# Moving the diagonal-score and attention-output PSUM copies from ScalarE to VectorE in the last two attention groups

A Trainium2 kernel in raw Bass, reviewed for correctness before it was run.

## The reference

~~~python
import numpy as np
import jax
import jax.numpy as jnp
def _softmax(x, axis=-1):
    return jax.nn.softmax(x, axis=axis)
def _gelu(x):
    return jax.nn.gelu(x, approximate=True)
def _silu(x):
    return jax.nn.silu(x)
def _sigmoid(x):
    return jax.nn.sigmoid(x)
def _layernorm(x, axis=-1, eps=1e-05):
    m = jnp.mean(x, axis=axis, keepdims=True)
    v = jnp.var(x, axis=axis, keepdims=True)
    return (x - m) / jnp.sqrt(v + eps)
def _scatter_add(tgt, idx, src, axis=0):
    return tgt.at[idx].add(src)
def _segment_sum(src, seg, n):
    return jax.ops.segment_sum(src, seg, n)
kernel_name = 'mk_macaron_d1_jaxref_r4_7a5e9a'
def setup_inputs(seed: int=0):
    np.random.seed(seed)
    _w = jnp.asarray
    def _L0_attn_setup():
        import jax, jax.numpy as jnp
        import numpy as np
        DIM = 256
        NUM_HEADS = 16
        DIM_HEAD = DIM // NUM_HEADS
        def _softmax(logits, axis=-1):
            logits = logits - jnp.max(logits, axis=axis, keepdims=True)
            e = jnp.exp(logits)
            return e / jnp.sum(e, axis=axis, keepdims=True)
        key = jax.random.key(seed)
        kx, kq, kk, kv, ko = jax.random.split(key, 5)
        s = 1.0 / np.sqrt(DIM)
        return {'x': jax.random.normal(kx, (4, 512, DIM), dtype=jnp.float32), 'Wq': jax.random.uniform(kq, (DIM, DIM), jnp.float32, -s, s), 'Wk': jax.random.uniform(kk, (DIM, DIM), jnp.float32, -s, s), 'Wv': jax.random.uniform(kv, (DIM, DIM), jnp.float32, -s, s), 'Wo': jax.random.uniform(ko, (DIM, DIM), jnp.float32, -s, s)}
    _L0_attn_in = _L0_attn_setup()
    def _L0_ffn_setup():
        import jax, jax.numpy as jnp
        import numpy as np
        BLOCK = 16
        _GRID = jnp.array([0.0, 0.5, 1.0, 1.5, 2.0, 3.0, 4.0, 6.0], dtype=jnp.float32)
        _MID = jnp.array([0.25, 0.75, 1.25, 1.75, 2.5, 3.5, 5.0], dtype=jnp.float32)
        def fp4_quant_dequant(x):
            shape = x.shape
            xb = x.reshape(shape[:-1] + (shape[-1] // BLOCK, BLOCK))
            scale = jnp.max(jnp.abs(xb), axis=-1, keepdims=True) / 6.0
            scale = jnp.maximum(scale, jnp.float32(1e-12))
            xn = xb / scale
            idx = jnp.searchsorted(_MID, jnp.abs(xn))
            q = _GRID[idx] * jnp.sign(xn) * scale
            return q.reshape(shape)
        def fp4_linear(x, w):
            xq = fp4_quant_dequant(x)
            wq = fp4_quant_dequant(w)
            return jnp.einsum('bsk,nk->bsn', xq, wq)
        key = jax.random.key(seed)
        k1, k2, k3, k4 = jax.random.split(key, 4)
        H, I = (256, 704)
        x = jax.random.normal(k1, (4, 1024, H), dtype=jnp.float32)
        w_gate = jax.random.normal(k2, (I, H), dtype=jnp.float32) * 0.02
        w_up = jax.random.normal(k3, (I, H), dtype=jnp.float32) * 0.02
        w_down = jax.random.normal(k4, (H, I), dtype=jnp.float32) * 0.02
        return {'x': x, 'w_gate': w_gate, 'w_up': w_up, 'w_down': w_down}
    _L0_ffn_in = _L0_ffn_setup()
    _d = {'L0_attn_x': _L0_attn_in['x'], 'L0_attn_Wq': _L0_attn_in['Wq'], 'L0_attn_Wk': _L0_attn_in['Wk'], 'L0_attn_Wv': _L0_attn_in['Wv'], 'L0_attn_Wo': _L0_attn_in['Wo'], 'L0_ffn_w_gate': _L0_ffn_in['w_gate'], 'L0_ffn_w_up': _L0_ffn_in['w_up'], 'L0_ffn_w_down': _L0_ffn_in['w_down']}
    _x0 = _d['L0_attn_x']
    _d['L0_attn_x'] = jax.random.normal(jax.random.fold_in(jax.random.key(seed), 1), (8, 1024, 256), dtype=_x0.dtype)
    del _x0
    return _d
def reference(L0_attn_x, L0_attn_Wq, L0_attn_Wk, L0_attn_Wv, L0_attn_Wo, L0_ffn_w_gate, L0_ffn_w_up, L0_ffn_w_down):
    def _L0_attn_ref(x, Wq, Wk, Wv, Wo):
        import jax, jax.numpy as jnp
        import numpy as np
        DIM = 256
        NUM_HEADS = 16
        DIM_HEAD = DIM // NUM_HEADS
        def _softmax(logits, axis=-1):
            logits = logits - jnp.max(logits, axis=axis, keepdims=True)
            e = jnp.exp(logits)
            return e / jnp.sum(e, axis=axis, keepdims=True)
        B, T, D = x.shape
        H, Dh = (NUM_HEADS, DIM_HEAD)
        q = (x @ Wq.T).reshape(B, T, H, Dh).transpose(0, 2, 1, 3)
        k = (x @ Wk.T).reshape(B, T, H, Dh).transpose(0, 2, 1, 3)
        v = (x @ Wv.T).reshape(B, T, H, Dh).transpose(0, 2, 1, 3)
        scale = Dh ** (-0.5)
        logits = jnp.einsum('bhqd,bhkd->bhqk', q, k) * scale
        causal_mask = jnp.triu(jnp.ones((T, T), dtype=bool), k=1)
        neg = -jnp.finfo(logits.dtype).max
        logits = jnp.where(causal_mask, neg, logits)
        attn = _softmax(logits, axis=-1)
        out = jnp.einsum('bhqk,bhkd->bhqd', attn, v)
        out = out.transpose(0, 2, 1, 3).reshape(B, T, D)
        return out @ Wo.T
    def _L0_ffn_ref(x, w_gate, w_up, w_down):
        import jax, jax.numpy as jnp
        import numpy as np
        BLOCK = 16
        _GRID = jnp.array([0.0, 0.5, 1.0, 1.5, 2.0, 3.0, 4.0, 6.0], dtype=jnp.float32)
        _MID = jnp.array([0.25, 0.75, 1.25, 1.75, 2.5, 3.5, 5.0], dtype=jnp.float32)
        def fp4_quant_dequant(x):
            shape = x.shape
            xb = x.reshape(shape[:-1] + (shape[-1] // BLOCK, BLOCK))
            scale = jnp.max(jnp.abs(xb), axis=-1, keepdims=True) / 6.0
            scale = jnp.maximum(scale, jnp.float32(1e-12))
            xn = xb / scale
            idx = jnp.searchsorted(_MID, jnp.abs(xn))
            q = _GRID[idx] * jnp.sign(xn) * scale
            return q.reshape(shape)
        def fp4_linear(x, w):
            xq = fp4_quant_dequant(x)
            wq = fp4_quant_dequant(w)
            return jnp.einsum('bsk,nk->bsn', xq, wq)
        gate = fp4_linear(x, w_gate)
        y = fp4_linear(x, w_up)
        h = jax.nn.silu(gate) * y
        return fp4_linear(h, w_down)
    x = L0_attn_x
    x = x + 0.5 * _L0_ffn_ref(_layernorm(x, axis=-1), L0_ffn_w_gate, L0_ffn_w_up, L0_ffn_w_down)
    x = x + _L0_attn_ref(_layernorm(x, axis=-1), L0_attn_Wq, L0_attn_Wk, L0_attn_Wv, L0_attn_Wo)
    x = x + 0.5 * _L0_ffn_ref(_layernorm(x, axis=-1), L0_ffn_w_gate, L0_ffn_w_up, L0_ffn_w_down)
    return x
_drawn_inputs = setup_inputs
def setup_inputs(seed=0):
    import zlib
    import numpy as np
    out = dict(_drawn_inputs(seed))
    spreads = {}
    factors = {'L0_attn_Wq': 5.036, 'L0_attn_Wk': 4.892}
    for name, (base, spread) in spreads.items():
        noise = np.random.default_rng([zlib.crc32(name.encode()), seed]).standard_normal(out[name].shape)
        drawn = base * np.exp(spread * noise) if base else spread * noise
        out[name] = jnp.asarray(drawn.astype(out[name].dtype))
    for name, factor in factors.items():
        out[name] = (out[name] * factor).astype(out[name].dtype)
    return out
~~~

## The kernel before

This version passed the check below.

Parts that the change does not touch are left out, as marked.

~~~python
import numpy as np
import concourse.bass as bass
from concourse import mybir
from contextlib import ExitStack
F32 = mybir.dt.float32
BF16 = mybir.dt.bfloat16
F32R = mybir.dt.float32r
U32 = mybir.dt.uint32
ALU = mybir.AluOpType
ACT = mybir.ActivationFunctionType
AX = mybir.AxisListType
P = 128
BATCH, SEQ, DIM = 8, 1024, 256
HIDDEN = 704
HEADS, DH = 16, 16
ROWS = BATCH * SEQ
TILES = ROWS // P
SEQ_TILES = SEQ // P
KD = DIM // P
KH = -(-HIDDEN // P)
LAST_H = HIDDEN - (KH - 1) * P
BLK = 16
NB_D, NB_H = DIM // BLK, HIDDEN // BLK
EPS = 1e-5
CHUNK = 512
HALF_H = HIDDEN // 2
EXPONENT_BITS = 0x7F800000
HALF_MANTISSA = 0x00400000
MAGIC_SCALE = float(2 ** 22)
MAGIC_FLOOR = 1.5 * MAGIC_SCALE
TIE_DOWN = 1.0 + 2.0 ** -22
SCALE_MIN = 1e-12
GROUP = 4
GROUPS = HEADS // GROUP
STACK = 6 * DH
STACK_MAX = STACK + 2
VCOLS = DH + 1
VPAD = 32
RING = 4
MASKED = -1.0e30
# ... lines 41 to 48 left out
def build(nc, x_in, wq_in, wk_in, wv_in, wo_in, wg_in, wu_in, wd_in, y_out):
    V, S, G, T = nc.vector, nc.scalar, nc.gpsimd, nc.tensor
    top = ExitStack()
    with top:
        def sem(name):
            return top.enter_context(nc.semaphore(name))
        def sb(ctx, name, shape, dt):
            return ctx.enter_context(nc.sbuf_tensor(name, shape, dt))
        gu_ps = top.enter_context(nc.psum_tensor("gu_ps", [P, 3, CHUNK], F32))
        xd_ps = top.enter_context(nc.psum_tensor("xd_ps", [P, CHUNK], F32))
        hT_ps = top.enter_context(nc.psum_tensor("hT_ps", [P, 2, CHUNK], F32))
        av_ps = top.enter_context(nc.psum_tensor("av_ps", [P, 2, CHUNK], F32))
# ... lines 61 to 90 left out
        qk_parts = [nc.dram_tensor(f"{n}_parts", [3, DIM, ROWS], BF16, kind="Internal").ap() for n in "qk"]
        v_ones = nc.dram_tensor("v_ones", [BATCH, GROUPS, P, SEQ_TILES, GROUP * VCOLS], F32, kind="Internal").ap()
        max_rows = nc.dram_tensor("max_rows", [BATCH * GROUPS, 2, GROUP * SEQ], BF16, kind="Internal").ap()
        attn_cols = nc.dram_tensor("attn_cols", [DIM, ROWS], F32, kind="Internal").ap()
        o_all = nc.dram_tensor("o_all", [BATCH * GROUPS, 2, P, CHUNK], F32, kind="Internal").ap()
        o_rows, inverse_all = (nc.dram_tensor(n, [BATCH * GROUPS, 2 * GROUP, DH, CHUNK], F32, kind="Internal").ap()
                               for n in ("o_rows", "inverse_all"))
        sum_rows = nc.dram_tensor("sum_rows", [BATCH * GROUPS, 2, GROUP, CHUNK], F32, kind="Internal").ap()
        inverse_rows = nc.dram_tensor("inverse_rows", [BATCH * GROUPS, 2 * GROUP, CHUNK], F32, kind="Internal").ap()
# ... lines 100 to 107 left out
        WN = KH * DIM
        W_CHUNKS = WN // CHUNK
        PARTS_W = 9
# ... lines 111 to 116 left out
        def weight_prep(ctx):
            W_TILES = WN // DIM
# ... lines 119 to 161 left out
            QKV, GATE, UP, OUT, DOWN = range(3), range(3, 6), range(6, 9), 9, range(10, 13)
# ... lines 163 to 274 left out
            def tensor(pe, part):
# ... lines 276 to 323 left out
                if part == 8:
                    pe.wait_ge(w_lo, len(groups) + 1)
            def scalar(act, part):
                def magnitude(w, cs):
# ... lines 328 to 368 left out
                if part == "gate 0":
# ... lines 370 to 372 left out
                    for q in DOWN:
                        low(q)
                    act.wait_ge(w_lo, len(groups))
                    S.copy(wdT_last_hi[0:LAST_H, :], wdT_last[0:LAST_H, :].bitcast(F32)).then_inc(w_lo, 1)
            return {"sync": sync, "tensor": tensor, "scalar": scalar, "vector": vector, "gpsimd": gpsimd}
        out_sem = {n: sem(f"out_{n}") for n in "aT_hi aT_lo proj resid".split()}
        A_RING, AHEAD = 4, 6
        OUT_CHUNKS = ROWS // CHUNK
        OUT_FIRST = 6
        OUT_PARTS = 9
# ... lines 383 to 390 left out
        def output_projection(ctx, last_group):
            s = out_sem
            CT = CHUNK // P
# ... lines 394 to 477 left out
        def feed_forward(phase, store, begin=None, end=None, parts=0):
            base = phase * TILES
            s = ffn_sem
            BOTH = ("dscale", "nscale", "rec")
            with ExitStack() as ctx:
# ... lines 483 to 486 left out
                NB = NB_H + NB_D
                OF_H, OF_Z = slice(0, NB_H), slice(NB_H, NB)
# ... lines 489 to 510 left out
                GU_BANKS = [slice(a, min(a + CHUNK, 2 * HIDDEN)) for a in range(0, 2 * HIDDEN, CHUNK)]
# ... lines 512 to 515 left out
                def done(eng, name, i):
# ... lines 517 to 521 left out
                    eng.wait_ge(s[name], i + before)
                def early(i, first=1):
                    return isinstance(i, int) and first <= i <= 2
                def steps(name, eng, step, finish, each=None):
# ... lines 526 to 542 left out
                with nc.Block() as block:
                    @block.vector
                    def _(dve):
# ... lines 546 to 583 left out
                        def step(i, par):
# ... lines 585 to 637 left out
                            if ok(i + 6):
                                done(dve, "stats", i + 6)
                                done(dve, "shift", i + 5)
                            if ok(i + 2) and not (early(i, -2) and i == -2):
                                xT_low(i + 2, par)
                            if ok(i + 6):
                                V.bn_aggr(aggr[:], stats[:]).then_inc(s["aggr"], 1)
                        def other_batches(i):
# ... lines 646 to 648 left out
                            elif (i + AHEAD) % SEQ_TILES == 0:
                                dve.wait_ge(x_loaded[(i + AHEAD) // SEQ_TILES], 16)
                        steps("vector", dve, step, finish, other_batches if phase == 0 else None)
                    @block.gpsimd
                    def _(pool):
# ... lines 654 to 676 left out
                        def step(i, par):
                            if ok(i - 2) and not early(i - 1):
                                scaled(i - 2, par)
                            if ok(i + 2):
# ... lines 681 to 694 left out
                            if early(i):
                                scaled(i - 1, 1 - par)
                            if ok(i) or ok(i + 4):
                                of = slice(0 if ok(i) else NB_H, NB if ok(i + 4) else NB_H)
                                done(pool, "amax_z", i + 4)
                                done(pool, "amax_h", i)
                                done(pool, "rec", i - 1)
                                pool.nop(nofuse=True)
                                G.tensor_scalar(dscale[:, of], amax[:, of], TIE_DOWN / 6.0, SCALE_MIN * TIE_DOWN,
                                                ALU.mult, ALU.max).then_inc(s["dscale"], 1)
                            if ok(i + 5) and not early(i, 0):
                                shifted(i + 5)
                            if ok(i) or ok(i + 4):
                                done(pool, "hq", i - 2)
                                done(pool, "xq", i + 2)
                                pool.nop(nofuse=True)
                                G.tensor_scalar(nscale[:, par, of], amax[:, of], -1.0 / 6.0, -SCALE_MIN,
                                                ALU.mult, ALU.min).then_inc(s["nscale"], 1)
                            if ok(i + 4) and not early(i, 0):
                                over_scale_z(i, par)
                            if ok(i):
# ... lines 716 to 723 left out
                    def _(act):
# ... lines 725 to 742 left out
                        def step(i, par):
# ... lines 744 to 746 left out
                            if ok(i):
                                done(act, "h", i - 1)
                                done(act, "gate", i)
                                S.activation(silu[:], gate_ps, ACT.Silu).then_inc(s["silu"], 1)
                            if ok(i - 1) and not (phase == 0 and early(i) and i == 1):
                                done(act, "g_z", i + 2)
                                magnitude_h(i - 1, 1 - par)
                            if early(i, 2):
                                hT_high(0)
                            if ok(i + 3):
                                done(act, "g_h", i - 1 if early(i) else i - 2)
                                done(act, "g_z", i + 2)
                                done(act, "v_z", i + 3)
                                S.activation(av_z.bitcast(F32R), v_z[:, 1 - par, :], ACT.Abs,
                                             scale=MAGIC_SCALE).then_inc(s["av_z"], 1)
                            if phase == 0 and isinstance(i, int) and i == -3:
                                begin["scalar"](act, "first magnitudes")
                            if phase == 0 and isinstance(i, int) and i == 0:
                                begin["scalar"](act, "gate 0")
                            if early(i, -2) and i == -2:
                                xT_high(0, par)
                            if ok(i + 5):
                                done(act, "v_z", i + 3)
                                done(act, "shift", i + 5)
                                S.activation(z[:, 1 - par, :], x_tile(i + 5), ACT.Identity, bias=shift[:],
                                             scale=rstd[:]).then_inc(s["z"], 1)
                            if ok(i + 2) and not (early(i, -2) and i == -2):
                                done(act, "up", i)
                                xT_high(i + 2, par)
                            if ok(i - 2) and not early(i, 2):
                                hT_high(i - 2)
                        steps("scalar", act, step, finish)
                    @block.tensor
                    def _(pe):
# ... lines 781 to 800 left out
                        def finish():
                            done(pe, "resid", TILES - 4)
                            if not end:
                                keep_busy(pe, down_ps, wguT[0][:, 0, :], 16)
                            done(pe, "hT_lo", TILES - 3)
                            down_project(hT, down_ps)
                            turn_h(TILES - 2, hT_flat)
                            if end:
                                end["tensor"](pe, "turned")
                            else:
                                done(pe, "h", TILES - 1)
                                keep_busy(pe, gu_ps[:, 0, :], wguT[0][:, 0, :], 6)
# ... lines 813 to 857 left out
        att_sem = {n: sem(f"att_{n}") for n in
                   ("cleared smax masked reduced mx mT m_hi m_lo m_stored scoresA scoresB probsA probsB diag taken causal pv "
                    "o_sb o_sent sums o_packed inverse inverse_sent inverse_spread o_loaded ao filled").split()}
        stack_loaded = [sem(f"stack_loaded{r}") for r in range(RING)]
        values_loaded = [sem(f"values_loaded{r}") for r in range(RING)]
        max_loaded = [sem(f"max_loaded{r}") for r in range(RING)]
        ao_stored = sem("ao_stored")
        LOADS = 6 + 6
        PRODUCTS = [(part, n) for part, times in ((0, 3), (1, 2), (2, 1)) for n in range(times)]
        def fill_stacks(sp, b, g, slots):
# ... lines 868 to 872 left out
            for slot in slots:
                part, n = PRODUCTS[slot]
                sp.dma_start(qs[slot:STACK:len(PRODUCTS), :, :], q[part]).then_inc(stack_loaded[r], 16)
                sp.dma_start(ks[slot:STACK:len(PRODUCTS), :, :], k[n]).then_inc(stack_loaded[r], 16)
        def fill_values(sp, b, g):
            r = g % RING
# ... lines 879 to 881 left out
        def fill(sp, b, g):
            fill_stacks(sp, b, g, range(len(PRODUCTS)))
            fill_values(sp, b, g)
        qkv_sem = {n: sem(f"qkv_{n}") for n in
# ... lines 886 to 888 left out
        CT = CHUNK // P
        CHUNKS = ROWS // CHUNK
        FIRST_CHUNKS = 2
        RESTS = 3
# ... lines 893 to 910 left out
        def has_chunk(c):
            return not isinstance(c, int) or 0 <= c < CHUNKS
        def chunk_tile(c, t):
            return flat(xs[:, bass.ds(c * CT + t, 1), :])
# ... lines 915 to 994 left out
        def qkv_gpsimd(pool, c, par, turn):
# ... lines 996 to 1003 left out
            if c in STACK_ENDS_AT:
                qkv_part_done(pool, "lo", c, 3, 4)
                fill_ends(pool, *divmod(STACK_ENDS_AT.index(c), GROUP))
        def fill_ends(pool, r, h):
            G.memset(ring[r][1][STACK:STACK_MAX, h, :], -1.0).then_inc(att_sem["filled"], 1)
# ... lines 1009 to 1031 left out
        def qkv_tensor(pe, c, par, turn):
            s = qkv_sem
            qkv_done(pe, "zT_lo", c)
            qkv_project(pe, c, (0, 1) if c else (1,))
            if has_chunk(c + 1):
                qkv_transpose(pe, c + 1)
# ... lines 1038 to 1128 left out
        UNITS = []
# ... lines 1130 to 1134 left out
        NU = len(UNITS)
        several = [u for u in UNITS if u[1] > 1]
        single = [u for u in UNITS if u[1] == 1]
        SEVERAL_AT = (6, 13, 18, 23, 29, 35)
        UNITS = [(several if at in SEVERAL_AT else single).pop(0) for at in range(NU)]
# ... lines 1140 to 1155 left out
        def reduce_unit(dve, b, g, u, ps):
# ... lines 1157 to 1161 left out
            if c == t // 4:
                dve.nop(nofuse=True)
                for e in range(per):
                    last = V.tensor_tensor_reduce(
                        out=ps[:, e * w:(e + 1) * w], in0=ps[:, e * w:(e + 1) * w],
                        in1=mask_qk[:, CHUNK - w:CHUNK], scale=1.0, scalar=MASKED, op0=ALU.add, op1=ALU.max,
                        accum_out=part_max[:, h0 + e, t, c:c + 1])
            else:
                last = V.tensor_reduce(part_max[:, h0:h0 + per, t, c],
                                       ps[:, 0:per * w].rearrange("p (h w) -> p h w", h=per),
# ... lines 1172 to 1182 left out
        def m_hi(act, b, g, ps):
            n = b * GROUPS + g
            once(act, "mT", n, 1)
            if not (isinstance(n, int) and n == 0):
                act.wait_ge(att_sem["m_stored"], n * 16)
            S.copy(mT[:, 0, :], ps[0:GROUP * SEQ_TILES, 0:P]).then_inc(att_sem["m_hi"], 1)
# ... lines 1189 to 1203 left out
        EARLY = 19
        FIRST = ([("unit", 0, u) for u in range(NU)] + [("unit", 1, u) for u in range(6)] + [("turn_max", 0)]
                 + [("unit", 1, u) for u in range(6, EARLY)])
        TURN = FIRST.index(("turn_max", 0))
        FIRST_AT = 5
        HEAD_PLAN = {}
        for c in range(FIRST_AT, CHUNKS - 1):
            HEAD_PLAN.update({(c, "v1"): 1, (c, "v2"): 1, (c, "v3"): 1, (c + 1, "qk0"): 2})
        HEAD_PLAN.update({(CHUNKS - 1, "qk1"): 2, (CHUNKS - 1, "qk2"): 2, (CHUNKS - 1, "qk3"): 1, (CHUNKS - 1, "v1"): 1,
                          (CHUNKS - 1, "v2"): 1, (CHUNKS - 1, "v3"): 1})
        assert sum(HEAD_PLAN.values()) == len(FIRST)
        head_at, seen = {}, 0
        for where, count in HEAD_PLAN.items():
            head_at[where] = range(seen, seen + count)
            seen += count
        TURN_CHUNK, TURN_SLOT = next(where for where, es in head_at.items() if TURN in es)
        assert TURN_SLOT == "qk0" and TURN_CHUNK < CHUNKS - 1 and TURN == head_at[TURN_CHUNK, "qk0"][-1]
        STACK_ENDS_AT = range(2, 2 + 2 * GROUP)
        def head_bank(e):
            return gu_ps[:, e % 2, :]
        def head_bank_free(pe, e):
            kind, g, *which = FIRST[e]
            if kind == "unit":
                once(pe, "reduced", g * NU, which[0] + 1)
            else:
                once(pe, "m_lo", g, 1)
        def head_banks_free(pe, c):
# ... lines 1231 to 1233 left out
        def head_units(pe, c, where):
            for e in head_at.get((c, where), ()):
# ... lines 1236 to 1240 left out
                if kind == "turn_max":
                    turn_max(pe, 0, g, head_bank(e))
                else:
                    if which[0] == 0:
                        loaded(pe, 0, g)
# ... lines 1246 to 1304 left out
                    chunks(step)
            return {"vector": vector, "gpsimd": gpsimd, "tensor": tensor, "scalar": scalar, "sync": sync}
        def attention(projection):
            s = att_sem
            NG = BATCH * GROUPS
            STEPS = [[(0, 0)], [(0, 3), (0, 1)], [(0, 2)], [(1, 0)], [(1, 4)], [(1, 1)], [(1, 7), (1, 5)], [(1, 2)],
                     [(1, 6)], [(1, 3)]]
            NS = len(STEPS)
            HALF = 3
            def columns(j, t):
                return CHUNK - max(0, t - 4 * j) * P
            def pieces(i):
                at = 0
                for j, t in STEPS[i]:
                    yield j, t, at, columns(j, t)
                    at += columns(j, t)
            PER_ROW = 2 * GROUP * CHUNK // P
            widths = [sum(columns(j, t) for j, t in step) for step in STEPS]
            on_diag = [sum(t >= 4 * j for j, t in step) for step in STEPS]
            DIAG = [i for i in range(NS) if on_diag[i] and i != 1]
            DIVIDE_STEP = 2
            MAX_STEP = 5
            turned = list(range(MAX_STEP, NS)) + list(range(MAX_STEP))
            units_of, seen = {}, 0
            for i in turned:
                first = round(NU * seen / sum(widths))
                seen += widths[i]
                units_of[i] = [(2 if i >= MAX_STEP else 1, u) for u in range(first, round(NU * seen / sum(widths)))]
            assert EARLY == sum(len(units_of[i]) for i in range(MAX_STEP, NS))
            SLOTS = {0: (0, 0, 0, 0, 0), 1: (0, 1, 0, 0, 0), 2: (1, 0, 0, 1, 0), 3: (1, 0, 1, 0, 1), 4: (1, 1, 0, 1, 1),
                     5: (1, 1, 1, 1, 1)}
            BANKS = 3
            ENTRIES, plan = [], {}
            def enter(what):
                ENTRIES.append(what)
                return len(ENTRIES) - 1
            for i in range(NS):
                plan[i], left = [], list(units_of[i])
                for part, count in enumerate(SLOTS[len(left)]):
                    plan[i].append(("part", part))
                    for n in range(count):
                        plan[i].append(("entry", enter(("unit", *left.pop(0)))))
                    if i == MAX_STEP and part == 4:
                        plan[i].append(("entry", enter(("turn_max",))))
            NE = len(ENTRIES)
# ... lines 1350 to 1354 left out
            o_inverse = sb(top, "o_inverse", [P, CHUNK], F32)
            o_sb = sb(top, "o_sb", [P, CHUNK], F32)
            LAST = (BATCH - 1, GROUPS - 1)
            def before(b, g):
                if g:
                    return b, g - 1
                return (b - 1, GROUPS - 1) if b else None
            def send_half(sp, b, g, j):
                n = b * GROUPS + g
                once(sp, "o_sb", n * 2 + j, 1)
                sp.dma_start(o_all[n, j, :, :], o_sb[:, :]).then_inc(s["o_sent"], 16)
                sp.dma_start(sum_rows[n, j, :, :], o_sb[DH:P:VPAD, :]).then_inc(s["o_sent"], 16)
            def load_sums(sp, b, g):
                n = b * GROUPS + g
                sp.wait_ge(s["o_sent"], min(64 * (n + 1) + 32, 64 * BATCH * GROUPS))
                once(sp, "inverse", n, 0)
                sp.dma_start(sums[:, :], sum_rows[n, :, :, :].rearrange("j h (q c) -> (j h q) c", c=PER_ROW)
# ... lines 1372 to 1413 left out
            with ExitStack() as ctx:
                probs = sb(ctx, "probs", [P, 2, 2, 2, CHUNK], F32)
                diag_scores = sb(ctx, "diag_scores", [P, 2, 2, 2 * P], F32)
                ring.append(group_buffers(ctx, 2))
                ring[1] = (*second_stacks, sb(ctx, "v_group1", [P, SEQ_TILES, GROUP, VCOLS], F32))
                ring.append(group_buffers(ctx, 3))
                scores = wide
                o_ps, turn_ps = bank[0], bank[1:1 + BANKS]
                max_bank = turn_ps[bank_of["turn_max",]]
                pairs = (("scoresA", "probsA"), ("scoresB", "probsB"))
                def groups(eng, group):
                    for b in range(BATCH):
# ... lines 1426 to 1431 left out
                with nc.Block() as block:
                    @block.sync
                    def _(sp):
                        projection["sync"](sp)
                        qkv_read(sp)
                        fill_stacks(sp, 0, 2, range(len(PRODUCTS)))
                        qkv_stored(sp)
                        fill_values(sp, 0, 2)
                        fill_values(sp, 0, 1)
                        def group(b, g, last):
                            n = b * GROUPS + g
                            prev, nxt = before(b, g), later(b, g, 3, last)
                            if prev:
                                send_half(sp, *prev, 1)
                            if nxt:
                                once(sp, "pv", n * NS, 0)
                                fill(sp, *nxt)
                            if prev and before(*prev):
                                send_out(sp, *before(*prev))
                            send_half(sp, b, g, 0)
                            if prev:
                                load_sums(sp, *prev)
                            if prev:
                                send_inverse(sp, *prev)
                                spread_inverse(sp, *prev)
                                load_group(sp, *prev)
                                load_inverse(sp, *prev)
                        groups(sp, group)
                        once(sp, "pv", (NG - GROUPS + 1) * NS, 0)
                        for c in range(A_RING):
                            load_out(sp, c)
                    @block.tensor
                    def _(pe):
                        projection["tensor"](pe)
                        pe.wait_ge(qkv_sem["rest"], 4 * CHUNKS)
                        def bank_free(b, g, e):
                            e -= BANKS
                            while True:
                                if e < 0:
                                    prev = before(b, g)
                                    if prev is None:
                                        once(pe, "reduced", 0, NU + EARLY)
                                        once(pe, "m_lo", 0, 1)
                                        return
                                    (b, g), e = prev, e + NE
                                last = isinstance(b, int) and b == BATCH - 1
                                kind, *which = ENTRIES[e]
                                n = b * GROUPS + g
                                if kind == "unit" and later(b, g, which[0], last):
                                    once(pe, "reduced", (n + which[0]) * NU, which[1] + 1)
                                    return
                                if kind == "turn_max" and later(b, g, 1, last):
                                    once(pe, "m_lo", n + 1, 1)
                                    return
                                e -= BANKS
                        def score_head(b, g, i, pair, e):
                            qs, ks, _ = ring[g % RING]
                            n = b * GROUPS + g
                            h = 2 * pair + e
                            if e == 0:
                                once(pe, pairs[pair][1], n * NS, i)
                                if n == 0 and i == 0 and pair == 1:
                                    pe.wait_ge(qkv_sem["v_sb"], 2 * CHUNKS)
                            for j, t, at, w in pieces(i):
                                mm = T.matmul(scores[pair][:, e, at:at + w], ks[0:STACK_MAX, h, t * P:(t + 1) * P],
                                              qs[0:STACK_MAX, h, (j + 1) * CHUNK - w:(j + 1) * CHUNK],
                                              start=at == 0, stop=True, skip_group_check=True)
                            if on_diag[i] and i not in DIAG:
                                out = scores[pair][:, e, 0:on_diag[i] * P].rearrange("p (n q) -> p n q", q=P)
                                mm = T.matmul(out, ident_bf[:],
                                              mask_kq[:].unsqueeze(1).broadcast_to([P, on_diag[i], P]),
                                              start=False, stop=True, skip_group_check=True)
                            if e == 1:
                                mm.then_inc(s[pairs[pair][0]], 1)
                        def values(b, g, i):
                            vs = ring[g % RING][2]
                            n = b * GROUPS + g
                            for name in ("probsA", "probsB"):
                                once(pe, name, n * NS, i + 1)
                            if i in DIAG:
                                once(pe, "diag", n * len(DIAG), DIAG.index(i) + 1)
                            first, last = i in (0, HALF), i in (HALF - 1, NS - 1)
                            if first:
                                once(pe, "o_sb", n * 2, i // HALF)
                            for j, t, at, w in pieces(i):
                                for h in range(GROUP):
                                    mm = T.matmul(o_ps[h * VPAD:h * VPAD + VCOLS, CHUNK - w:CHUNK],
                                                  vs[:, t, h, :],
                                                  probs[:, h // 2, i % 2, h % 2, at:at + w],
                                                  start=first, stop=last, skip_group_check=True)
                            mm.then_inc(s["pv"], 1)
                        def group(b, g, last):
                            n = b * GROUPS + g
                            prev = before(b, g)
                            if b == 0:
                                pe.wait_ge(s["filled"], (g + 1) * GROUP)
                            pe.wait_ge(values_loaded[g % RING], b * 16 + 16)
                            pe.wait_ge(max_loaded[g % RING], b * 16 + 16)
                            for i in range(NS):
                                if i == MAX_STEP and later(b, g, 2, last):
                                    loaded(pe, *later(b, g, 2, last))
                                for what, at in plan[i]:
                                    if what == "part" and at < 4:
                                        score_head(b, g, i, at // 2, at % 2)
                                    elif what == "part" and i:
                                        if n == 0 and i == 1:
                                            once(pe, "cleared", 0, 2)
                                        values(b, g, i - 1)
                                    elif what == "part" and prev:
                                        values(*prev, NS - 1)
                                    elif what == "entry":
                                        kind, *which = ENTRIES[at]
# ... lines 1544 to 1550 left out
                        groups(pe, group)
                        values(*LAST, NS - 1)
                    @block.scalar
                    def _(act):
                        projection["scalar"](act)
                        act.wait_ge(s["cleared"], 2)
                        def copy_out(b, g, j):
                            n = b * GROUPS + g
                            once(act, "pv", n * NS, (HALF, NS)[j])
                            if n or j:
                                act.wait_ge(s["o_sent"], 32 * (2 * n + j))
                            S.copy(o_sb[:, :], o_ps[:, :]).then_inc(s["o_sb"], 1)
                        def group(b, g, last):
                            n = b * GROUPS + g
                            prev, nxt = before(b, g), later(b, g, 1, last)
                            for i, w in enumerate(widths):
                                if i == MAX_STEP + 2 and nxt:
                                    store_max(act, *nxt)
                                if i == MAX_STEP + 3 and nxt:
                                    load_max(act, *nxt)
                                d = DIAG.index(i) if i in DIAG else None
                                first = 0 if d is None else on_diag[i] * P
                                for pair, (sc, pr) in enumerate(pairs):
                                    once(act, sc, n * NS, i + 1)
                                    once(act, "pv", n * NS, i - 1)
                                    if first:
                                        S.copy(diag_scores[:, pair, :, 0:first],
                                               scores[pair][:, :, 0:first]).then_inc(s["taken"], 1)
                                    S.activation(probs[:, pair, i % 2, :, first:w], scores[pair][:, :, first:w],
                                                 ACT.Exp, scale=DH ** -0.5).then_inc(s[pr], 1)
                                if first:
                                    once(act, "causal", n * (2 * len(DIAG)), 2 * d + 2)
                                    S.activation(probs[:, :, i % 2, :, 0:first], diag_scores[:, :, :, 0:first],
                                                 ACT.Exp, scale=DH ** -0.5).then_inc(s["diag"], 1)
                                if i == 0 and prev:
                                    copy_out(*prev, 1)
                                if i == HALF:
                                    copy_out(b, g, 0)
                                if i == MAX_STEP and nxt:
                                    m_hi(act, *nxt, max_bank)
                        groups(act, group)
                        copy_out(*LAST, 1)
                    @block.gpsimd
                    def _(pool):
                        projection["gpsimd"](pool)
                        def causal(b, g, d):
                            n = b * GROUPS + g
                            count = on_diag[DIAG[d]]
                            for pair in range(2):
                                once(pool, "taken", n * (2 * len(DIAG)), 2 * d + pair + 1)
                                pool.nop(nofuse=True)
                                block_of = (diag_scores[:, pair, :, 0:count * P]
                                            .rearrange("p h (n q) -> p h n q", q=P))
                                G.affine_select(out=block_of, in_=block_of, compare_op=ALU.is_ge, fill=MASKED, base=0,
                                                pattern=[[0, 2], [0, count], [1, P]], channel_multiplier=-1
                                                ).then_inc(s["causal"], 1)
                        def group(b, g, last):
                            n = b * GROUPS + g
                            prev = before(b, g)
                            for d in range(len(DIAG)):
                                causal(b, g, d)
                                if DIAG[d] == DIVIDE_STEP and prev and before(*prev):
                                    divide(pool, *before(*prev))
                                if n < 2 and d < GROUP:
                                    qkv_read(pool)
                                    if n == 1:
                                        qkv_stored(pool)
                                    once(pool, "causal", n * (2 * len(DIAG)), 2 * d + 2)
                                    fill_ends(pool, n + 2, d)
                        groups(pool, group)
                        divide(pool, *before(*LAST))
                    @block.vector
                    def _(dve):
                        projection["vector"](dve)
                        once(dve, "reduced", 0, NU + EARLY)
                        V.memset(o_ps[:, :], 1.0).then_inc(s["cleared"], 1)
                        dve.wait_ge(s["cleared"], 2)
                        def group(b, g, last):
                            prev, nxt = before(b, g), later(b, g, 1, last)
                            for i in range(NS):
                                units = [(later(b, g, ahead, last), u, turn_ps[bank_of["unit", ahead, u]])
                                         for ahead, u in units_of[i] if later(b, g, ahead, last)]
                                if i == MAX_STEP and nxt:
                                    finish_max(dve, *nxt)
                                for of, u, ps in units[:1]:
                                    reduce_unit(dve, *of, u, ps)
                                if i == MAX_STEP + 1 and nxt:
                                    m_lo(dve, *nxt, max_bank)
                                for of, u, ps in units[1:]:
                                    reduce_unit(dve, *of, u, ps)
                                if i == MAX_STEP + 2 and prev:
                                    one_over(dve, *prev)
                        groups(dve, group)
            return {"sync": [lambda sp: send_half(sp, *LAST, 1), lambda sp: send_out(sp, *before(*LAST))] +
                            [lambda sp, step=step: step(sp, *LAST) for step in
                             (load_sums, send_inverse, spread_inverse, load_group, load_inverse, send_out)],
                    "vector": lambda dve: one_over(dve, *LAST), "gpsimd": lambda pool: divide(pool, *LAST)}
        feed_forward(0, store=False, begin=weight_prep, end=qkv_begin, parts=PARTS_W)
        projection = project_qkv()
        until_qkv.close()
        last_group = attention(projection)
        feed_forward(1, store=True, begin=lambda ctx: output_projection(ctx, last_group), parts=OUT_PARTS)
_INS = ["L0_attn_x", "L0_attn_Wq", "L0_attn_Wk", "L0_attn_Wv", "L0_attn_Wo", "L0_ffn_w_gate", "L0_ffn_w_up",
        "L0_ffn_w_down"]
def kernel(**inputs):
    import numpy as _np
    import concourse.bacc as _bacc
    from concourse import mybir as _mybir
    from concourse.bass_utils import run_bass_kernel_spmd as _run
    nc = _bacc.Bacc("TRN2", target_bir_lowering=False, num_devices=1)
    arrays, args = {}, []
    for name in _INS:
        a = _np.ascontiguousarray(inputs[name])
        arrays[f"in_{name}"] = a
        args.append(nc.dram_tensor(f"in_{name}", a.shape, _mybir.dt.from_np(a.dtype), kind="ExternalInput").ap())
    shape = arrays["in_L0_attn_x"].shape
    args.append(nc.dram_tensor("out_y", shape, _mybir.dt.float32, kind="ExternalOutput").ap())
# ... lines 1668 to 1671 left out
~~~

## The change

Near the end of attention VectorE has no more row-maximum units to reduce, while ScalarE still carries the exponentials and the PSUM evacuations. For the last group, and for the late steps of the group before it, the change gives VectorE the diagonal-score copies; in the last group it also takes two of the output copies. ScalarE can then go straight to its exponentials. TensorE gets an extra wait on `taken` before it overwrites scores that VectorE reads, and the existing semaphores keep their totals.

~~~diff
--- before.py
+++ after.py
@@ -1322,8 +1322,10 @@
             widths = [sum(columns(j, t) for j, t in step) for step in STEPS]
             on_diag = [sum(t >= 4 * j for j, t in step) for step in STEPS]
             DIAG = [i for i in range(NS) if on_diag[i] and i != 1]
             DIVIDE_STEP = 2
+            def spare_vector(n, i):
+                return n == NG - 1 or (n == NG - 2 and i > MAX_STEP)
             MAX_STEP = 5
             turned = list(range(MAX_STEP, NS)) + list(range(MAX_STEP))
             units_of, seen = {}, 0
             for i in turned:
@@ -1483,14 +1485,19 @@
                                 if kind == "turn_max" and later(b, g, 1, last):
                                     once(pe, "m_lo", n + 1, 1)
                                     return
                                 e -= BANKS
+                        def taken_by_vector(pe, n, i, pair):
+                            n, i = (n, i - 1) if i else (n - 1, NS - 1)
+                            if n >= 0 and i in DIAG and spare_vector(n, i):
+                                once(pe, "taken", n * (2 * len(DIAG)), 2 * DIAG.index(i) + pair + 1)
                         def score_head(b, g, i, pair, e):
                             qs, ks, _ = ring[g % RING]
                             n = b * GROUPS + g
                             h = 2 * pair + e
                             if e == 0:
                                 once(pe, pairs[pair][1], n * NS, i)
+                                taken_by_vector(pe, n, i, pair)
                                 if n == 0 and i == 0 and pair == 1:
                                     pe.wait_ge(qkv_sem["v_sb"], 2 * CHUNKS)
                             for j, t, at, w in pieces(i):
                                 mm = T.matmul(scores[pair][:, e, at:at + w], ks[0:STACK_MAX, h, t * P:(t + 1) * P],
@@ -1572,20 +1579,20 @@
                                 first = 0 if d is None else on_diag[i] * P
                                 for pair, (sc, pr) in enumerate(pairs):
                                     once(act, sc, n * NS, i + 1)
                                     once(act, "pv", n * NS, i - 1)
-                                    if first:
+                                    if first and not spare_vector(n, i):
                                         S.copy(diag_scores[:, pair, :, 0:first],
                                                scores[pair][:, :, 0:first]).then_inc(s["taken"], 1)
                                     S.activation(probs[:, pair, i % 2, :, first:w], scores[pair][:, :, first:w],
                                                  ACT.Exp, scale=DH ** -0.5).then_inc(s[pr], 1)
                                 if first:
                                     once(act, "causal", n * (2 * len(DIAG)), 2 * d + 2)
                                     S.activation(probs[:, :, i % 2, :, 0:first], diag_scores[:, :, :, 0:first],
                                                  ACT.Exp, scale=DH ** -0.5).then_inc(s["diag"], 1)
-                                if i == 0 and prev:
+                                if i == 0 and prev and not spare_vector(n, i):
                                     copy_out(*prev, 1)
-                                if i == HALF:
+                                if i == HALF and not spare_vector(n, i):
                                     copy_out(b, g, 0)
                                 if i == MAX_STEP and nxt:
                                     m_hi(act, *nxt, max_bank)
                         groups(act, group)
@@ -1624,10 +1631,24 @@
                         projection["vector"](dve)
                         once(dve, "reduced", 0, NU + EARLY)
                         V.memset(o_ps[:, :], 1.0).then_inc(s["cleared"], 1)
                         dve.wait_ge(s["cleared"], 2)
+                        def take_diagonal(n, i):
+                            d, first = DIAG.index(i), on_diag[i] * P
+                            for pair in range(2):
+                                once(dve, pairs[pair][0], n * NS, i + 1)
+                                if pair == 0:
+                                    once(dve, "diag", n * len(DIAG), d)
+                                V.tensor_copy(diag_scores[:, pair, :, 0:first],
+                                              scores[pair][:, :, 0:first]).then_inc(s["taken"], 1)
+                        def take_output(b, g, j):
+                            n = b * GROUPS + g
+                            once(dve, "pv", n * NS, (HALF, NS)[j])
+                            dve.wait_ge(s["o_sent"], 32 * (2 * n + j))
+                            V.tensor_copy(o_sb[:, :], o_ps[:, :]).then_inc(s["o_sb"], 1)
                         def group(b, g, last):
                             prev, nxt = before(b, g), later(b, g, 1, last)
+                            n = b * GROUPS + g
                             for i in range(NS):
                                 units = [(later(b, g, ahead, last), u, turn_ps[bank_of["unit", ahead, u]])
                                          for ahead, u in units_of[i] if later(b, g, ahead, last)]
                                 if i == MAX_STEP and nxt:
@@ -1637,8 +1658,15 @@
                                 if i == MAX_STEP + 1 and nxt:
                                     m_lo(dve, *nxt, max_bank)
                                 for of, u, ps in units[1:]:
                                     reduce_unit(dve, *of, u, ps)
+                                if spare_vector(n, i):
+                                    if i in DIAG:
+                                        take_diagonal(n, i)
+                                    if i == 0:
+                                        take_output(*prev, 1)
+                                    if i == HALF:
+                                        take_output(b, g, 0)
                                 if i == MAX_STEP + 2 and prev:
                                     one_over(dve, *prev)
                         groups(dve, group)
             return {"sync": [lambda sp: send_half(sp, *LAST, 1), lambda sp: send_out(sp, *before(*LAST))] +
~~~

## The check

The check is the build for the chip, then a run in the instruction-level simulator with its race detector on. The run must end, and the outputs must be finite and agree with the reference within bounds. The ways it can end:

A. it passes
B. a data race: two accesses to the same memory (SBUF, PSUM or DRAM) that nothing orders, a PSUM bank conflict among them
C. a semaphore race: a wait that different increments can meet, or an increment or clear that is not ordered with a wait and can change what the wait sees
D. deadlock or hang: instructions wait on each other for ever, whether the build finds the cycle, the simulator stops, or the run times out
E. NaN or inf turns up in an output or on the way
F. wrong values: finite, but they differ from the reference by more than the check allows
G. a read of memory that was never written or still holds another tile's data, or an access out of bounds
H. the build refuses the kernel: no space, an operand or instruction that the hardware rules do not allow, or a check of the builder such as low-precision accumulation
I. the chip stops the program with an error

## The review, before the run

**Numbers.** NG = 32, NS = 10, DIAG = [0, 2, 4, 6, 8]. `spare_vector` holds for n = 30 at i = 6..9 and for all of n = 31. VectorE takes diagonals (30,6), (30,8) and all five of group 31. It also takes output halves (30,1) and (31,0).

**`taken` counts.** ScalarE makes increments 1..306 and VectorE 307..320.
- VectorE's first copy waits `diag` >= 153. ScalarE posts that after its own increment 306, so the handover is ordered.
- GpSimd's waits at n*10+2d+pair+1 still match, because VectorE goes pair 0 then pair 1. Safe.

**`diag_scores` reuse.** This buffer has one slot. `once(dve, "diag", n * len(DIAG), d)` waits for ScalarE's read of the previous block. That read itself followed `causal`, so GpSimd's in-place select is finished too. Safe.

**TensorE overwriting `scores`.** The `probsA`/`probsB` waits no longer cover the diagonal read. `taken_by_vector` adds it at the following step: (30,7), (30,9), (31,1), (31,3), (31,5), (31,7), (31,9). The value 2d+pair+1 is right for each pair. At i = 0 the previous step is 9, which is not in DIAG. Safe.

**`o_sb` and `o_ps`.**
- ScalarE makes increments up to 61, VectorE 62 and 63, ScalarE 64.
- `values` waits 61, 62 and 63 before starting the next half, and each copier waits `pv`, so the increments are ordered and `o_ps` is not overwritten early.
- `o_sent` thresholds are 32*61 and 32*62, the same formula as `copy_out`.

**Deadlock.**
- In group 30, `m_lo` precedes the step-6 take. It needs `m_hi` from ScalarE's step 5, which does not depend on that take.
- `one_over(29)` precedes the (30,8) take. Its sums need only half (30,0).
- In group 31, `take_output(30, 1)` needs `pv` 310, issued by TensorE at i = 0.
- `divide(29)` needs `taken` of (31,2), which comes before `take_output(31, 0)`.
- `one_over(30)` needs half (31,0), copied at i = 3.
- No cycle found.

**Shapes, dtypes, numerics.** Both sides are fp32 [128, 2, first] with first = 128 or 256. `tensor_copy` gives the same values. VectorE may read PSUM. No uninitialised read is added.

**Least trusted place: the score banks themselves.** `scores[pair]` is two PSUM banks, one per e. At a moved diagonal step ScalarE runs

`S.activation(probs[:, pair, i % 2, :, first:w], scores[pair][:, :, first:w], ...)`

and VectorE runs

`V.tensor_copy(diag_scores[:, pair, :, 0:first], scores[pair][:, :, 0:first])`.

Columns are disjoint, but both instructions touch the same two banks on all 128 partitions. In every moved step w > first (512/128, 256/128 or 512/256), so both reads really happen.

Both engines are released by the same `scoresA`/`scoresB` count. ScalarE additionally waits `pv` for step i-2. VectorE additionally waits `diag` for the previous diagonal step. Neither wait refers to the other engine's access in this step. ScalarE's later `causal` wait comes after this Exp, so it does not help. Formerly the copy and the Exp were both on ScalarE and ran in order.

The Trainium skill's "PSUM — Partial Sum Buffer" says that two different engines on the same bank and quadrant collide even when both only read, and at disjoint columns. It asks for guarding by bank, not by address. The first exposure is (30,6), with `scores[0]` columns 256:512 against 0:256. VectorE should be nearly idle by then, so an actual overlap is likely.

An ordering here could come from the copy waiting on `probsA`/`probsB`, or the Exp on `taken`. The remaining doubt is whether the detector counts two reads as a bank conflict. If it does not, everything else checked holds.

A 0.37, B 0.55, C 0.02, D 0.03, E 0.005, F 0.01, G 0.005, H 0.005, I 0.005

Forecast: B

## The result

The version failed with a data race.

~~~text
PsumBankConflict: PSUM bank conflict (core 0): DVE READ(hT_ps) and the earlier Activation READ(hT_ps) both use PSUM bank 4, partitions 0-31, and nothing orders them: the earlier instruction is Activation instruction #1931 and engine DVE is only synchronized with Activation instructions through #1930. Two engines may not access one 2048-byte PSUM bank within the same 32-partition quadrant at the same time, reads included and whether or not their bytes overlap (here partitions 0-127 on Activation and 0-127 on DVE): the bank is one single-ported RAM per partition and the hardware does not arbitrate. On trn2 the NEFF runs to completion and NRT reports TRAINIUM_NC_ERROR_TYPE_PSUM_COLLISION (NRT_EXEC_COMPLETED_WITH_ERR, code 1004), a colliding read can return corrupted data and a colliding Activation or DVE write is mostly dropped; measured for every pairing of a PE write, an Activation read or write and a DVE read or write in one block, clean across quadrants and across banks. Order the two with a semaphore wait, or put them on different banks. (neuron-cc's scheduler fences such pairs, in a pass concourse does not run; Tile serializes the accesses to each PSUM bank.)
Prior Instruction I-16431 : ACT Activation wait:S[att_pv]>=305 out=[dt.float32@probs_set+256:[[4096, 128], [512, 2], [1, 256]]] in=[dt.float32@hT_ps_set+256:[[1024, 128], [512, 2], [1, 256]], 0, 0.25, 0] func=ActivationFunctionType.Exp  update:S[att_probsA]++1
Current Instruction I-22670 : DVE TensorCopy wait:S[att_diag]>=153 out=[dt.float32@diag_scores_set:[[1024, 128], [1, 512]]] in=[dt.float32@hT_ps_set:[[1024, 128], [512, 2], [1, 256]]]  update:S[att_taken]++1
~~~

## The repair

A later version passed the same check. Against the failing version:

~~~diff
--- before.py
+++ after.py
@@ -1480,29 +1480,24 @@
                                 kind, *which = ENTRIES[e]
                                 n = b * GROUPS + g
                                 if kind == "unit" and later(b, g, which[0], last):
                                     once(pe, "reduced", (n + which[0]) * NU, which[1] + 1)
                                     return
                                 if kind == "turn_max" and later(b, g, 1, last):
                                     once(pe, "m_lo", n + 1, 1)
                                     return
                                 e -= BANKS
-                        def taken_by_vector(pe, n, i, pair):
-                            n, i = (n, i - 1) if i else (n - 1, NS - 1)
-                            if n >= 0 and i in DIAG and spare_vector(n, i):
-                                once(pe, "taken", n * (2 * len(DIAG)), 2 * DIAG.index(i) + pair + 1)
                         def score_head(b, g, i, pair, e):
                             qs, ks, _ = ring[g % RING]
                             n = b * GROUPS + g
                             h = 2 * pair + e
                             if e == 0:
                                 once(pe, pairs[pair][1], n * NS, i)
-                                taken_by_vector(pe, n, i, pair)
                                 if n == 0 and i == 0 and pair == 1:
                                     pe.wait_ge(qkv_sem["v_sb"], 2 * CHUNKS)
                             for j, t, at, w in pieces(i):
                                 mm = T.matmul(scores[pair][:, e, at:at + w], ks[0:STACK_MAX, h, t * P:(t + 1) * P],
                                               qs[0:STACK_MAX, h, (j + 1) * CHUNK - w:(j + 1) * CHUNK],
                                               start=at == 0, stop=True, skip_group_check=True)
                             if on_diag[i] and i not in DIAG:
                                 out = scores[pair][:, e, 0:on_diag[i] * P].rearrange("p (n q) -> p n q", q=P)
                                 mm = T.matmul(out, ident_bf[:],
@@ -1574,19 +1569,21 @@
                                 if i == MAX_STEP + 2 and nxt:
                                     store_max(act, *nxt)
                                 if i == MAX_STEP + 3 and nxt:
                                     load_max(act, *nxt)
                                 d = DIAG.index(i) if i in DIAG else None
                                 first = 0 if d is None else on_diag[i] * P
                                 for pair, (sc, pr) in enumerate(pairs):
                                     once(act, sc, n * NS, i + 1)
                                     once(act, "pv", n * NS, i - 1)
-                                    if first and not spare_vector(n, i):
+                                    if first and pair and spare_vector(n, i):
+                                        once(act, "taken", n * (2 * len(DIAG)), 2 * d + 2)
+                                    elif first:
                                         S.copy(diag_scores[:, pair, :, 0:first],
                                                scores[pair][:, :, 0:first]).then_inc(s["taken"], 1)
                                     S.activation(probs[:, pair, i % 2, :, first:w], scores[pair][:, :, first:w],
                                                  ACT.Exp, scale=DH ** -0.5).then_inc(s[pr], 1)
                                 if first:
                                     once(act, "causal", n * (2 * len(DIAG)), 2 * d + 2)
                                     S.activation(probs[:, :, i % 2, :, 0:first], diag_scores[:, :, :, 0:first],
                                                  ACT.Exp, scale=DH ** -0.5).then_inc(s["diag"], 1)
                                 if i == 0 and prev and not spare_vector(n, i):
@@ -1628,24 +1625,23 @@
                         divide(pool, *before(*LAST))
                     @block.vector
                     def _(dve):
                         projection["vector"](dve)
                         once(dve, "reduced", 0, NU + EARLY)
                         V.memset(o_ps[:, :], 1.0).then_inc(s["cleared"], 1)
                         dve.wait_ge(s["cleared"], 2)
                         def take_diagonal(n, i):
                             d, first = DIAG.index(i), on_diag[i] * P
-                            for pair in range(2):
-                                once(dve, pairs[pair][0], n * NS, i + 1)
-                                if pair == 0:
-                                    once(dve, "diag", n * len(DIAG), d)
-                                V.tensor_copy(diag_scores[:, pair, :, 0:first],
-                                              scores[pair][:, :, 0:first]).then_inc(s["taken"], 1)
+                            once(dve, pairs[1][0], n * NS, i + 1)
+                            once(dve, "diag", n * len(DIAG), d)
+                            once(dve, "taken", n * (2 * len(DIAG)), 2 * d + 1)
+                            V.tensor_copy(diag_scores[:, 1, :, 0:first],
+                                          scores[1][:, :, 0:first]).then_inc(s["taken"], 1)
                         def take_output(b, g, j):
                             n = b * GROUPS + g
                             once(dve, "pv", n * NS, (HALF, NS)[j])
                             dve.wait_ge(s["o_sent"], 32 * (2 * n + j))
                             V.tensor_copy(o_sb[:, :], o_ps[:, :]).then_inc(s["o_sb"], 1)
                         def group(b, g, last):
                             prev, nxt = before(b, g), later(b, g, 1, last)
                             n = b * GROUPS + g
                             for i in range(NS):
~~~

## Which parts matter

Each of these was run through the same check:

- only the part of the repair at lines 1499 to 1499 (from `taken_by_vector(pe, n, i, pair)`) of the failing version: failed with a data race, as before
- only the part of the repair at lines 1583 to 1583 (from `if first and not spare_vector(n, i):`) of the failing version: failed with a data race, as before
- only the part of the repair at lines 1637 to 1642 (from `for pair in range(2):`) of the failing version: deadlocked ("DeadlockException: Deadlock detected! / simulate(): machine quiescent with 11 timeline(s) still parked — deadlock: /   core 0 I-12860: parked on DeviceAcquire { device: Engine { engine: PE, component: WAIT_STAGE }, role: OTHER, parts: DeviceParts { mask: 65535, mode: 0 } }")
- the repair without its part at lines 1489 to 1492 (from `def taken_by_vector(pe, n, i, pair):`) of the failing version: passed the check
- the repair without its part at lines 1583 to 1583 (from `if first and not spare_vector(n, i):`) of the failing version: deadlocked ("DeadlockException: Deadlock detected! / simulate(): machine quiescent with 42 timeline(s) still parked — deadlock: /   core 0 I-12867: parked on DeviceAcquire { device: Engine { engine: PE, component: WAIT_STAGE }, role: OTHER, parts: DeviceParts { mask: 65535, mode: 0 } }")
- the repair without its part at lines 1637 to 1642 (from `for pair in range(2):`) of the failing version: failed with a data race, as before

## Why

**The fault.** Before the change ScalarE did both jobs in a diagonal step: it copied `scores[pair][:, :, 0:first]` and then ran the Exp on `scores[pair][:, :, first:w]`. One engine ran both in order. After the change `if first and not spare_vector(n, i):` skips the ScalarE copy, and VectorE does it in `take_diagonal`. The columns are disjoint, but `scores[pair]` holds one bank per `e`, and both instructions read both banks on all 128 partitions.

**Matching the message.** ScalarE waits `once(act, "pv", n * NS, i - 1)`; 305 = 30·10 + 6 − 1. VectorE waits `once(dve, "diag", n * len(DIAG), d)`; 153 = 30·5 + 3, and DIAG[3] is step 6. So this is n = 30, i = 6, the first step that `spare_vector` moves. There `first` is 256 and `w` is 512. The Exp reads `hT_ps_set+256`, 256 columns in each of two banks, and posts `att_probsA`. The copy reads `hT_ps_set`, columns 0 to 255 of the same two banks, and posts `att_taken`. This is pair 0.

Both engines are released by the same `scoresA` count, 307. ScalarE's other wait concerns TensorE's earlier values product. VectorE's `diag` wait concerns ScalarE's previous diagonal block. Neither refers to the other engine's access in this step. The tool says so: VectorE is synchronized through #1930, and the Exp is #1931.

**The repair.** Two parts remove the fault.
- At 1583, ScalarE takes the pair 0 copy back; with VectorE's pair 0 copy removed by the other part, that bank pair again has one reading engine. For pair 1 it waits `once(act, "taken", n * (2 * len(DIAG)), 2 * d + 2)` before its Exp. VectorE's read of `scores[1]` is therefore finished before ScalarE reads those banks.
- At 1637 to 1642, VectorE copies pair 1 only, after `once(dve, "taken", ..., 2 * d + 1)`. That wait keeps the shared `taken` counter in order: ScalarE's pair 0 increment first, VectorE's second.

This is a real ordering, not a silenced check. It gives up half of the moved diagonal copies.

**What the runs decide.** Neither part works alone. With 1583 alone VectorE still copies pair 0, and the race remains. Without 1637 to 1642 the race remains too.

With 1637 to 1642 alone the run deadlocks. ScalarE has made increments up to 306, the last at (30,4). In `take_diagonal` VectorE's wait for 307 stands before its own copy, and ScalarE skips its copy at that step. Nothing can produce 307. Leaving out 1583 from the full repair has the same missing increment and also deadlocks.

**What does not matter.** Removing the definition of `taken_by_vector` is cleanup; the repair passed with it kept. Removing only its call left the race. In the repaired design the call is not needed: ScalarE's pair 1 Exp follows VectorE's read, so TensorE's `probsB` wait covers that read. The two parts with the call kept were not run.

**Not settled.** The check stopped at the first conflict. The other moved diagonal steps and pair 1 have the same code and the same missing order, but no run reports them. Keeping both copies on VectorE and making each Exp wait on `taken` was not run. The identity of #1930 is not shown.

## On a chip

Yes, where the two reads overlap in time: the skill's "PSUM — Partial Sum Buffer" reports ScalarE and VectorE reads of one bank and quadrant raising `PSUM_COLLISION` on every execute tried, disjoint columns included, with colliding reads returning mostly wrong data and the run ending with status 1004. Here both reads are released by the same score count, so overlap is plausible, but no run shown measures their timing.

## The review in hindsight

The review was right, at the right place. The deciding step was to check what each engine waits for at a moved diagonal step and to find that "Neither wait refers to the other engine's access in this step", then to apply the ordering rule by bank and quadrant instead of by address. It named (30,6), columns 256:512 against 0:256 of `scores[0]`, which is exactly the reported pair. One of its two suggested orderings, the Exp waiting on `taken`, is what the repair uses for pair 1.

The real weakness is the 0.37 left on a pass, because of "whether the detector counts two reads as a bank conflict". The page it cited already says reads against reads collide, and the check's own wording counts PSUM bank conflicts as races. The remark that "an actual overlap is likely" was not needed either: the tool complains that nothing orders the two.

## What to carry to other kernels

When one of two PSUM reads moves to another engine, the program order that used to separate them is gone. Check every remaining access by bank and 32-partition quadrant, counting reads against reads and disjoint columns as conflicts. A common producer semaphore releases both engines and orders neither against the other; if they share a bank and quadrant, one must be ordered after the other's completion by a wait. If the moved instruction also shares a counting semaphore with the old engine, recount who supplies each value, since a wait added without its increment deadlocked here.
